# A change to a kernel

A Trainium2 kernel in raw Bass. Each change is traced through the code before it is run; then its result is given, and at the end why.

## The inputs

From the reference program:

~~~python
kernel_name = 'mk_gnn_resnorm_d1_gnn_r8_4a25e2'
_drawn_inputs = setup_inputs
def setup_inputs(seed: int=0):
    np.random.seed(seed)
    _w = jnp.asarray
    def _rec_inputs():
        import jax
        import jax.numpy as jnp
        _gk = jax.random.key(seed)
        x = -0.0005121 + 1.001 * jax.random.normal(jax.random.fold_in(_gk, 1), (12500, 64), jnp.float32)
        src = jax.random.randint(jax.random.fold_in(_gk, 2), (400000,), 0, 12500, jnp.int32)
        dst = jnp.minimum((12500 * jax.random.uniform(jax.random.fold_in(_gk, 3), (400000,)) ** 2.0).astype(jnp.int32), 99999)
        _o = jnp.argsort(dst, stable=True)
        src = src[_o]
        dst = dst[_o]
        edge_attr_64 = -8.16379e-05 + 0.999858 * jax.random.normal(jax.random.fold_in(_gk, 12), (400000, 64), jnp.float32)
        return (x, src, dst, edge_attr_64)
    x, src, dst, edge_attr_64 = _rec_inputs()
    def _L0_gnn_setup():
        import jax, jax.numpy as jnp
        import numpy as np
        N_NODES = 6250
        N_EDGES = 200000
        HID = 64
        key = jax.random.key(seed)
        ks = jax.random.split(key, 8)
        node_feat = jax.random.normal(ks[0], (N_NODES, HID), dtype=jnp.float32)
        edge_feat = jax.random.normal(ks[1], (N_EDGES, HID), dtype=jnp.float32)
        src = jax.random.randint(ks[2], (N_EDGES,), 0, N_NODES, dtype=jnp.int32)
        dst = jax.random.randint(ks[3], (N_EDGES,), 0, N_NODES, dtype=jnp.int32)
        s1 = 1.0 / np.sqrt(HID)
        s2 = 1.0 / np.sqrt(2 * HID)
        W1 = jax.random.uniform(ks[4], (HID, 2 * HID), jnp.float32, -s1, s1)
        b1 = jax.random.uniform(ks[5], (2 * HID,), jnp.float32, -s1, s1)
        W2 = jax.random.uniform(ks[6], (2 * HID, HID), jnp.float32, -s2, s2)
        b2 = jax.random.uniform(ks[7], (HID,), jnp.float32, -s2, s2)
        return {'node_feat': node_feat, 'edge_feat': edge_feat, 'src': src, 'dst': dst, 'W1': W1, 'b1': b1, 'W2': W2, 'b2': b2}
    _L0_gnn_all = _L0_gnn_setup()
    _L0_gnn_in = {k: v for k, v in _L0_gnn_all.items() if k in ('W1', 'b1', 'W2', 'b2')}
    del _L0_gnn_all
    return {'x': x, 'src': src, 'dst': dst, 'edge_attr_64': edge_attr_64, 'L0_gnn_W1': _L0_gnn_in['W1'], 'L0_gnn_b1': _L0_gnn_in['b1'], 'L0_gnn_W2': _L0_gnn_in['W2'], 'L0_gnn_b2': _L0_gnn_in['b2']}
def setup_inputs(seed=0):
    import zlib
    import numpy as np
    out = dict(_drawn_inputs(seed))
    spreads = {}
    factors = {'L0_gnn_b1': 3.143}
    for name, (base, spread) in spreads.items():
        noise = np.random.default_rng([zlib.crc32(name.encode()), seed]).standard_normal(out[name].shape)
        drawn = base * np.exp(spread * noise) if base else spread * noise
        out[name] = jnp.asarray(drawn.astype(out[name].dtype))
    for name, factor in factors.items():
        out[name] = (out[name] * factor).astype(out[name].dtype)
    return out
~~~

## The kernel

This version passes the check below. Parts that the changes do not touch are left out, as marked.

~~~python
import math
import numpy as np
from collections import namedtuple
from contextlib import ExitStack
import concourse.bass as bass
from concourse import mybir
P = 128
LN_EPS = 1e-5
PARTS = 3
TOP = 256
CROWS = 90
SLOT = 12
FINE = 16
RARE = 1e-7
PACE = 7.4
Unit = namedtuple("Unit", "first width nodes block row passes")
Slot = namedtuple("Slot", "group col n width key_cols pieces")
Piece = namedtuple("Piece", "unit at cols opens closes")
def rare_above(mean, cap):
    if mean >= cap:
        return False
    term, total, k = math.exp(-mean + (cap + 1) * math.log(mean) - math.lgamma(cap + 2)), 0.0, cap + 1
    while term > 1e-30:
        total, k = total + term, k + 1
        term *= mean / k
    return total <= RARE
def plan(n_nodes, n_edges, counted, hi):
    before = lambda n: n_edges * math.sqrt(min(n, n_nodes) / n_nodes)
    spread = lambda e: math.sqrt(e * (1 - e / n_edges))
    end = 1
    while before(end) - 5.5 * spread(before(end)) < counted:
        end += 1
    def runs(n, w):
        d, t = before(n + w) - before(n), 1
        while not rare_above(d, P * t - (FINE - 1)):
            t += 1
        return t
    units, windows, n, block, row, made = [], [], 0, 0, 0, 0
    while n < end:
        best = None
        for w, nodes in ((1, 5), (2, 4), (3, 3), (4, 4)):
            ts = [runs(n + k * w, w) for k in range(nodes // w)]
            cost = sum(t * (85 + 86 * w) for t in ts) / nodes
            if best is None or cost < best[0]:
                best = cost, w, nodes, ts
        _, w, nodes, ts = best
        if units and made % P and units[-1].width != w and set(units[-1].passes) == {1} == set(ts):
            w = units[-1].width
            nodes = w * min(-made % P, {1: 5, 2: 2, 3: 1, 4: 1}[w])
            ts = [runs(n + k * w, w) for k in range(nodes // w)]
            assert set(ts) == {1}
        made += sum(ts)
        if row + nodes > P:
            block, row = block + 1, 0
        units.append(Unit(n, w, nodes, block, row, tuple(ts)))
        n, row = n + nodes, row + nodes
    passes = []
    for u, unit in enumerate(units):
        own = [(unit.first + k * unit.width, j) for k, t in enumerate(unit.passes) for j in range(t)]
        for i, (b, j) in enumerate(own):
            passes.append((u, (b - unit.first) * hi, unit.width, i == 0, i + 1 == len(own)))
            windows.append((b, unit.width, j))
    slots, at = [], 0
    while at < len(passes):
        width, n = passes[at][2], 1
        while (at + n < len(passes) and (at + n) % P and passes[at + n][2] == width and n < SLOT
               and (n + 1) * width <= SLOT):
            n += 1
        pieces = []
        for k in range(n):
            u, col, _, first, last = passes[at + k]
            if not pieces or pieces[-1].unit != u:
                pieces.append(Piece(u, k, [], first, False))
            pieces[-1].cols.append(col)
            pieces[-1] = pieces[-1]._replace(closes=last)
        slots.append(Slot(at // P, at % P, n, width, width * hi, pieces))
        at += n
    groups = -(-at // P)
    ranges = []
    for g in range(groups):
        low, high = windows[g * P][0], windows[min(at, g * P + P) - 1][0]
        a = math.floor((before(low) - 5.5 * spread(before(low))) / FINE) - 1
        b = math.ceil((before(high) + 5.5 * spread(before(high))) / FINE) + 1
        ranges.append((max(0, a), min(counted // FINE, b)))
    return units, slots, windows, ranges
def narrow_chunks(n_nodes, n_edges, chunk, wide, most):
    before = lambda n: n_edges * math.sqrt(min(n, n_nodes) / n_nodes)
    count = 0
    while count < most:
        at = chunk * (count + 1)
        node = math.ceil(n_nodes * ((at + 5.5 * math.sqrt(at * (1 - at / n_edges))) / n_edges) ** 2)
        mean = before(node + wide) - before(node + 1)
        tail = mean - chunk
        if tail <= 0 or math.exp(-tail * tail / (2 * mean)) > RARE:
            break
        count += 1
    return count
def in_sixteens(rows):
    return (0, rows // 16 * 16), (rows // 16 * 16, rows)
def within(value, top):
    return value if isinstance(value, int) else value.with_bounds(min_val=0, max_val=top)
def timeline(units, slots, groups, gathered, counted):
    cost = [x.n * (67 + 51 * x.width) + 290 for x in slots]
    S, total = len(slots), sum(cost)
    FIRST, LAST = 45.0, 20.0 + PACE * gathered
    begin, run = [], 0
    for c in cost:
        begin.append(FIRST + (LAST - FIRST) * run / total)
        run += c
    chunk = (LAST - 20.0) / gathered
    gathers_at = [[] for _ in range(S + 1)]
    s = 0
    for g in range(5 * gathered):
        while s < S and begin[s] < 20.0 + chunk * g / 5:
            s += 1
        gathers_at[s].append(divmod(g, 5))
    pairs = [(20.0 + chunk * (k + 2) + 5.0, "gather", k) for k in range(0, gathered - 1, 2)]
    pairs += [(42.0 + (LAST - 42.0) * (i + 1.) / counted, "count", i) for i in range(0, counted - 1, 2)]
    pairs.sort()
    jobs_at = [[] for _ in range(S + 1)]
    s = 0
    for q in range(0, len(pairs), 2):
        while s < S and begin[s] < pairs[min(q + 1, len(pairs) - 1)][0]:
            s += 1
        for k, (_, kind, i) in enumerate(pairs[q:q + 2], q):
            jobs_at[s] += [(2 * k, kind, i), (2 * k + 1, kind, i + 1)]
    kind, i = ("gather", gathered - 1) if gathered % 2 else ("count", counted - 1)
    jobs_at[S].append((2 * len(pairs), kind, i))
    return gathers_at, jobs_at
def build(nc, x, src, dst, edge_attr, w1, b1, w2, b2, out):
    f32, i32, i16, bf16 = mybir.dt.float32, mybir.dt.int32, mybir.dt.int16, mybir.dt.bfloat16
    f16 = mybir.dt.float16
    ALU, ACT, AX = mybir.AluOpType, mybir.ActivationFunctionType, mybir.AxisListType
    N, D = x.shape
    E = src.shape[0]
    HID = w1.shape[1]
    TILES = 5
    CHUNK = P * TILES
    NCH = E // CHUNK
    ROWS = NCH // TILES
    ROW = TILES * CHUNK
    RT = TILES * TILES
    CCH = CROWS * TILES
    GCH = NCH - CCH
    assert NCH % 2 == 1
    COUNTED = CCH * CHUNK
    assert NCH * CHUNK == E and ROWS * TILES == NCH and ROWS <= P
    SHIFT = 6
    WIN = 1 << SHIFT
    NWIN = -(-N // WIN)
    SLIM = WIN // 2
    NARROW_ROWS = narrow_chunks(N, E, CHUNK, SLIM, CCH) // TILES
    width_of = lambda kind, i: SLIM if kind == "count" and (i | 1) < NARROW_ROWS * TILES else WIN
    HI = -(-N // P)
    LOG_P = P.bit_length() - 1
    FH = 8
    FN = FH * P
    FB = N // FN
    FREST = HI - FB * FH
    LAST = N - (HI - 1) * P
    AGG = max(HI * P, N + WIN)
    assert FB % 2 == 0 and FREST == 2 and FREST * P <= 512
    FINES = ROW // FINE
    CFINE = CROWS * FINES
    UNITS, SLOTS, WINDOWS, RANGES = plan(N, E, COUNTED, HI)
    NU, NS, GROUPS = len(UNITS), len(SLOTS), len(RANGES)
    BLOCKS = UNITS[-1].block + 1
    assert UNITS[-1].first + UNITS[-1].nodes <= N and BLOCKS >= 4 and GROUPS <= P
    SPAN = max(b - a for a, b in RANGES)
    REC = 3 * FINE
    RUN = P // FINE
    PAD = max(0, max(RANGES[r // P][1] + RUN * j + RUN for r, (_, _, j) in enumerate(WINDOWS)) - CFINE)
    assert PAD <= 5 * P
    DENSE = [u for u, x in enumerate(UNITS) if max(x.passes) * P > TOP]
    single = lambda g: len({(w, j) for _, w, j in WINDOWS[g * P:g * P + P]}) == 1 and all(
        n - m == w for (m, w, _), (n, _, _) in zip(WINDOWS[g * P:g * P + P], WINDOWS[g * P + 1:g * P + P]))
    LISTED = next(g for g in range(GROUPS) if all(single(k) for k in range(g, GROUPS)))
    LIST = LISTED * P
    EVEN = [(a, b) for a in range(LISTED, GROUPS) for b in range(a + 1, GROUPS + 1)
# ... lines 180 to 182 left out
    BLOCK_UNITS = [[u for u, x in enumerate(UNITS) if x.block == b] for b in range(BLOCKS)]
    BLOCK_ROWS = [sum(UNITS[u].nodes for u in us) for us in BLOCK_UNITS]
    BLOCK_NODE = [UNITS[us[0]].first for us in BLOCK_UNITS]
    UNIT_END = {p.unit: s for s, x in enumerate(SLOTS) for p in x.pieces if p.closes}
    BLOCK_END = [UNIT_END[us[-1]] for us in BLOCK_UNITS]
    PIECES = [(s, k) for s, x in enumerate(SLOTS) for k in range(len(x.pieces))]
    SLOT_PIECES = [sum(len(x.pieces) for x in SLOTS[:s + 1]) for s in range(NS)]
    UNIT_PIECES = {SLOTS[s].pieces[k].unit: n + 1 for n, (s, k) in enumerate(PIECES)}
    EVICTED = []
# ... lines 192 to 196 left out
    EVICTION = {u: (k, i) for k, us in enumerate(EVICTED) for i, u in enumerate(us)}
    GROUP_FIRST = [next(s for s, x in enumerate(SLOTS) if x.group == g) for g in range(GROUPS)]
    GROUP_LAST = [max(s for s, x in enumerate(SLOTS) if x.group == g) for g in range(GROUPS)]
    GATHERS_AT, JOBS_AT = timeline(UNITS, SLOTS, GROUPS, GCH, CCH)
    PLACE = {(kind, i): place for jobs in JOBS_AT for place, kind, i in jobs}
    at_slots = lambda pairs: {s: [g for t, g in pairs if t == s] for s in {t for t, _ in pairs}}
    EARLY_GROUPS = 2
    later = range(EARLY_GROUPS, GROUPS)
    VISITS = [s for s in range(NS) if JOBS_AT[s]]
    TABLE_AT = {g: max([s for s in VISITS if GROUP_FIRST[g] - 11 < s < GROUP_FIRST[g] - 4] + [max(0, GROUP_FIRST[g] - 11)])
                for g in later}
    SEARCH_LOAD = at_slots([(max(0, TABLE_AT[g] - 13), g) for g in later])
    SEARCH = at_slots([(max(0, TABLE_AT[g] - 6), g) for g in later])
    SUBTRACT = at_slots([(max(0, TABLE_AT[g] - 1), g) for g in later])
    TURN_TABLE = at_slots([(TABLE_AT[g], g) for g in later])
    MULTIPLY, ADD_PARTS, TURN_SUMS, ADD_SUMS = {}, {}, {}, {}
# ... lines 213 to 218 left out
        to = min(s0 + n + 3, NS)
        calm = [t for t in range(to, NS) if not any(k in TURN_TABLE for k in range(t, t + 4))]
        to = ([t for t in calm if t in VISITS and t < to + 6] + calm[:1] + [NS])[0]
        TURN_SUMS.setdefault(to, []).append(b)
        ADD_SUMS.setdefault(min(to + 3, NS), []).append(b)
    XC = PARTS * D + 1
    LAG = 4
    assert all(JOBS_AT[s][0][0] % LAG == 0 for s in VISITS)
    OSLOTS = 4
    RING = 3
    TABLES = 3
    GSLOTS, XSLOTS, CSLOTS = 5, 5, 6
# ... lines 231 to 236 left out
    record_dram = nc.dram_tensor("edge_records", (CFINE + PAD, REC), i16, kind="Internal").ap()
    most_dram = nc.dram_tensor("fine_most", (CFINE,), i16, kind="Internal").ap()
    chunk_dram = nc.dram_tensor("chunk_rows", (2, NCH), i32, kind="Internal").ap()
    with ExitStack() as ctx:
        def sb(name, shape, dt=f32):
            return ctx.enter_context(nc.sbuf_tensor(name, shape, dt))
        def sem(name):
            return ctx.enter_context(nc.semaphore(name))
# ... lines 245 to 261 left out
        gmsg = sb("gmsg", [P, GSLOTS * TILES * D])
        xmsg = sb("xmsg", [P, XSLOTS * TILES * D])
        onehot = [sb(f"onehot{s}", [P, 2 * TILES * WIN]) for s in range(OSLOTS)]
        oh_lo = [sb(f"oh_lo{k}", [P, SLOT * P], bf16) for k in range(RING)]
# ... lines 266 to 283 left out
        w1_sb = sb("w1_sb", [P, HID])
        w2_sb = sb("w2_sb", [HID, D])
        b1_sb = sb("b1_sb", [HID, 1])
        b2_all = sb("b2_all", [P, D])
        eps = sb("eps", [P, 1])
        less_top = sb("less_top", [P, 1])
        zero = sb("zero", [P, 1])
        below_half = sb("below_half", [P, 1])
        ones_f = sb("ones_f", [P, 1])
        signs = sb("signs", [P, 3])
        signs_row = sb("signs_row", [1, 4])
        redo_i = sb("redo_i", [1, 1], i32)
        extra_row, least_row = (counts[0][0:1, 2 * k * NCH:2 * (k + 1) * NCH].bitcast(i32) for k in range(2))
        dst_i, src_i, rel = (lists[0:ROWS, k * ROW:(k + 1) * ROW] for k in range(3))
        dst_i, src_i = dst_i.bitcast(i32), src_i.bitcast(i32)
        stage = x_parts[0:ROWS, 0:HI * PARTS * D].bitcast(f32)
        src_f, hi = stage[:, 0:ROW], stage[0:CROWS, ROW:2 * ROW]
        record_out = counts[0][0:CROWS, 0:FINES * REC].bitcast(f32).rearrange("t (b k) -> t b k", k=REC // 2)
        pad_out = onehot[0][:, 0:5 * REC // 2]
        node_list, run_list = (counts[1][0:1, k * LIST:(k + 1) * LIST].bitcast(i16) for k in range(2))
        assert 2 * LIST <= HI * P - 2 * D and LISTED <= ROWS
        list_i = [onehot[1][0:LISTED, k * P // 2:(k + 1) * P // 2].bitcast(i16) for k in range(2)]
        list_f = [onehot[1][0:LISTED, (k + 1) * P:(k + 2) * P] for k in range(2)]
        XH = HI // 2
        x_all = counts[1][:, :].bitcast(f32)
        assert HI * P == 2 * HI * D
        x_half = [x_all[:, h * XH * D:(h + 1) * XH * D] for h in range(2)]
        x_cols = x_parts[:, :].rearrange("p (h c) -> p h c", c=XC)
        x_part = lambda h, k: x_cols[:, h * XH:(h + 1) * XH, k * D:(k + 1) * D]
        arena = x_parts[:, 0:HI * PARTS * D].bitcast(f32)
        hid = [arena[:, FN * k:FN * (k + 1)] for k in range(2)]
        view = lambda k: arena[:, 2 * FN + FH * D * k:2 * FN + FH * D * (k + 1)].rearrange("p (h f) -> p h f", h=FH)
        res, cen, sq, outb, x_res = ([view(2 * m + k) for k in range(2)] for m in range(5))
        assert 2 * FN + 10 * FH * D <= HI * PARTS * D // 2
        tot, var, std, rstd = ([keys[k][:, m * FH:(m + 1) * FH] for k in range(2)] for m in range(4))
        win_start = oh_lo[0][:, 0:2 * NWIN].bitcast(f32)
        counted_ps = ctx.enter_context(nc.psum_tensor("counted_ps", [P, 2048], f32))
        count_ps = [counted_ps[:, 1024 * k:1024 * k + 1024] for k in range(2)]
        unit_ps = [counted_ps[:, 512 * (k % 2 * 2 + i):512 * (k % 2 * 2 + i) + 512] for k, i in EVICTION.values()]
        chunk_ps = [ctx.enter_context(nc.psum_tensor(f"chunk_ps{k}", [P, 512], f32)) for k in range(2)]
        iota_ps = chunk_ps[1]
        key_pairs, lo_pairs, node_ps = iota_ps[:, 0:2 * HI], iota_ps[:, 2 * HI:2 * HI + P // 2], iota_ps[:, 384:384 + WIN]
        key_ps, lo_ps = key_pairs.bitcast(f16), lo_pairs.bitcast(f16)
        pair_ps = [chunk_ps[0][:, WIN * k:WIN * (k + 1)] for k in range(2)]
        sums_ps = ctx.enter_context(nc.psum_tensor("sums_ps", [P, 512], f32))
        turn_ps = ctx.enter_context(nc.psum_tensor("turn_ps", [P, 512], f32))
        consts_made, lists_made, idents_made = sem("consts_made"), sem("lists_made"), sem("idents_made")
        evens_made = sem("evens_made")
        dst_in, src_in, weights_in, x_in = sem("dst_in"), sem("src_in"), sem("weights_in"), sem("x_in")
        lists_moved, list_read, list_turned, list_kept = (sem("lists_moved"), sem("list_read"), sem("list_turned"),
                                                          sem("list_kept"))
        step, most_made, rel_made, records_made, chunk_made = (sem("step"), sem("most_made"), sem("rel_made"),
                                                               sem("records_made"), sem("chunk_made"))
        src_copied, src_scaled, wide_seen = sem("src_copied"), sem("src_scaled"), sem("wide_seen")
        turned = {n: sem(f"turned_{n}") for n in ("idx", "rel")}
        taken = {n: sem(f"taken_{n}") for n in ("idx", "rel")}
        most_out, records_out, chunk_out_done, chunk_rows_in = (sem("most_out"), sem("records_out"), sem("chunk_out_done"),
                                                                sem("chunk_rows_in"))
        x_pad, x_ones = sem("x_pad"), sem("x_ones")
        parted = [[sem(f"parted{h}_{k}") for k in range(PARTS)] for h in range(2)]
        rest = [sem("rest0"), sem("rest1")]
        biased = sem("biased")
        agg_zeroed, degrees_zeroed, over_zeroed = sem("agg_zeroed"), sem("degrees_zeroed"), sem("over_zeroed")
        most_in = [sem("most_in0"), sem("most_in1")]
        searched, run_ready = sem("searched"), sem("run_ready")
        records_in = [sem("records_in0"), sem("records_in1")]
        keys_ready, tables_turned, tables_copied = sem("keys_ready"), sem("tables_turned"), sem("tables_copied")
        slot_made, piece_used, iotas_set = sem("slot_made"), sem("piece_used"), sem("iotas_set")
        unit_kept, unit_checked = sem("unit_kept"), sem("unit_checked")
        block_summed, sums_copied, sums_turned = sem("block_summed"), sem("sums_copied"), sem("sums_turned")
        degrees_kept, parts_added = sem("degrees_kept"), sem("parts_added")
        cin = [sem(f"cin{s}") for s in range(CSLOTS)]
        gin = [sem(f"gin{s}") for s in range(GSLOTS)]
        gathered = [sem(f"gathered{s}") for s in range(XSLOTS)]
        marked, summed, added = sem("marked"), sem("summed"), sem("added")
        signs_made, signs_summed, redo_step, redo_known = (sem("signs_made"), sem("signs_summed"), sem("redo_step"),
                                                           sem("redo_known"))
        redo_in, redo_gathered, redo_marked = sem("redo_in"), sem("redo_gathered"), sem("redo_marked")
        redo_summed, redo_added = sem("redo_summed"), sem("redo_added")
        redo_done, redo_iota = sem("redo_done"), sem("redo_iota")
        x_res_in = [sem("x_res_in0"), sem("x_res_in1")]
        (hid_summed, hid_ready, y_summed, res_ready, tot_ready, cen_ready, sq_ready, var_ready, std_ready, rstd_ready,
         out_ready) = (sem(n) for n in ("hid_summed", "hid_ready", "y_summed", "res_ready", "tot_ready", "cen_ready",
                                        "sq_ready", "var_ready", "std_ready", "rstd_ready", "out_ready"))
        stored = [sem("stored0"), sem("stored1")]
        block = ctx.enter_context(nc.Block())
        in_chunk = lambda a: a.rearrange("t (s p j) -> t s j p", s=TILES, j=TILES)
        TURNED = {"idx": (in_chunk(src_f), [count_ps[0][:, 0:512], count_ps[0][:, 512:1024]], 4),
                  "rel": (in_chunk(rel), [chunk_ps[0], sums_ps], 4)}
        def turns(name):
            _, banks, per = TURNED[name]
            for g, k in enumerate(range(0, RT, per)):
                n = min(per, RT - k)
                yield k, n, banks[g % 2][:, 0:n * ROWS].rearrange("p (k t) -> p k t", k=n)
        NTURNS = {name: len(list(turns(name))) for name in TURNED}
        ADDED = {}
        half_of = lambda key: key[1] % 2 if key[0] == "chunk" else 0
        for s in range(NS + 1):
            for place, _, _ in JOBS_AT[s]:
                if place >= LAG:
                    ADDED["chunk", place - LAG] = len(ADDED) + 1
            if s == NS:
                for place in range(NCH - LAG, NCH):
                    ADDED["chunk", place] = len(ADDED) + 1
            for b in ADD_SUMS.get(s, []):
                ADDED["block", b] = len(ADDED) + 1
        ALL_ADDED = len(ADDED)
        assert ALL_ADDED == NCH + BLOCKS
        ADDED_BEFORE, latest = {}, [0, 0]
        for key, number in ADDED.items():
            ADDED_BEFORE[key], latest[half_of(key)] = latest[half_of(key)], number
        LISTS = 0
        runs_of = []
        for r, (b, w, j) in enumerate(WINDOWS):
            if j == 0:
                t = 1
                while r + t < len(WINDOWS) and WINDOWS[r + t][2] == t:
                    t += 1
                if r >= LIST:
                    break
                if runs_of and runs_of[-1][2:] == (w, t):
                    runs_of[-1] = runs_of[-1][0], runs_of[-1][1] + 1, w, t
                else:
                    runs_of.append((r, 1, w, t))
        NLISTS, EVENS = 2 * len(runs_of), len(EVEN) + 1
        CONSTS = 10
        assert sum(n * t for _, n, _, t in runs_of) == LIST
        @block.sync
        def _(sp):
            for to, of, done in ((src_i, src_v, src_in), (dst_i, dst_v, dst_in)):
                for a, b in in_sixteens(ROWS):
                    sp.dma_start(to[a:b, :], of[a:b, :]).then_inc(done, 16)
            def load_gathered(k):
                s = k % GSLOTS
                sp.dma_start(gmsg[:, s * TILES * D:(s + 1) * TILES * D], edge_v[CCH + k]).then_inc(gin[s], 16)
            def load_counted(i):
                s = i % CSLOTS
                sp.dma_start(cmsg[:, s * TILES * D:(s + 1) * TILES * D], edge_v[i]).then_inc(cin[s], 16)
            def load_most(g):
                a, b = RANGES[g]
                if g >= 2:
                    sp.wait_ge(searched, g - 1)
                sp.dma_start(most_b[g % 2][:, 0:b - a],
                             most_dram[a:b].rearrange("(o n) -> o n", o=1).broadcast_to([P, b - a])).then_inc(most_in[g % 2], 16)
            sp.wait_ge(consts_made, 1)
            sp.dma_start(record_dram[CFINE:CFINE + PAD, :].rearrange("(a b) k -> a (b k)", b=1),
                         pad_out[0:PAD, 0:REC // 2].bitcast(i16)).then_inc(records_out, 16)
# ... lines 431 to 467 left out
                        sp.wait_ge(summed, place + 1)
                        if kind == "gather":
                            load_gathered(after)
                        else:
                            load_counted(after)
            def load_x(b, k):
                sp.dma_start(x_res[k], x_v[:, bass.ds(within(b * FH, (FB - 1) * FH), FH), :]).then_inc(x_res_in[k], 16)
            sp.wait_ge(block_summed, BLOCKS)
            load_x(0, 0)
            load_x(1, 1)
            sp.wait_ge(redo_known, 1)
            redo = sp.value_load(redo_i[0:1, 0:1], min_val=0, max_val=1)
            sp.wait_ge(chunk_out_done, 16)
            with sp.If(0 < redo):
                for k, row in enumerate((extra_row, least_row)):
                    sp.dma_start(row, chunk_dram[k:k + 1, :]).then_inc(chunk_rows_in, 16)
                with sp.Fori(1, NCH + 1) as after:
                    c = (after - 1).with_bounds(min_val=0, max_val=NCH - 1)
                    sp.wait_ge(redo_done, after)
                    sp.dma_start(gmsg[:, 0:TILES * D], edge_v[c]).then_inc(redo_in, 16)
                    sp.dma_start(idx_redo[:, :], src_c[c]).then_inc(redo_in, 16)
            def store(b, k):
                sp.wait_ge(out_ready, b + 1)
                sp.dma_start(out_v[:, bass.ds(within(b * FH, (FB - 1) * FH), FH), :], outb[k]).then_inc(stored[k], 16)
            with sp.Fori(0, FB - 2, 2) as b:
                for k in range(2):
                    sp.wait_ge(res_ready, b + (k + 1))
                    load_x(b + (k + 2), k)
                    store(b + k, k)
            sp.wait_ge(res_ready, FB - 1)
            sp.dma_start(x_res[0][:, 0, :], x_v[:, HI - 2, :]).then_inc(x_res_in[0], 16)
            sp.dma_start(x_res[0][0:LAST, 1, :], x[(HI - 1) * P:, :]).then_inc(x_res_in[0], 16)
            store(FB - 2, 0)
            store(FB - 1, 1)
            sp.wait_ge(out_ready, FB + 1)
            sp.dma_start(out_v[:, HI - 2, :], outb[0][:, 0, :]).then_inc(stored[0], 16)
            sp.dma_start(out[(HI - 1) * P:, :], outb[0][0:LAST, 1, :]).then_inc(stored[0], 16)
            sp.wait_ge(stored[0], 16 * (FB // 2 + 2))
            sp.wait_ge(stored[1], 16 * (FB // 2))
        @block.gpsimd
        def _(pool):
            nc.gpsimd.memset(pad_out, 1.0e7).then_inc(consts_made, 1)
            nc.gpsimd.memset(ident[:, :], 0.0).then_inc(idents_made, 1)
            pool.wait_ge(idents_made, 1)
            nc.gpsimd.affine_select(out=ident[:, :], in_=ident[:, :], compare_op=ALU.not_equal, fill=1.0, base=0,
                                    pattern=[[-1, P]], channel_multiplier=1).then_inc(idents_made, 1)
            def iota(to, pattern, base, done, by_row=0):
                nc.gpsimd.iota(to, pattern=pattern, base=base, channel_multiplier=by_row,
                               allow_small_or_imprecise_dtypes=True).then_inc(done, 1)
            nc.gpsimd.memset(zeros_b[:, :], 0.0).then_inc(consts_made, 1)
            nc.gpsimd.memset(below_half[:, :], -(P - 1) / (2.0 * P)).then_inc(consts_made, 1)
            iota(iota_row[:, :], [[1, WIN]], 0, consts_made)
            iota(iota_key[:, :], [[1, 4 * HI]], 1, consts_made)
            iota(iota_lo[:, :], [[1, P]], 0, consts_made)
            nc.gpsimd.memset(ones_b[:, :], 1.0).then_inc(consts_made, 1)
            nc.gpsimd.memset(eps[:, :], LN_EPS).then_inc(consts_made, 1)
            nc.gpsimd.memset(less_top[:, :], -float(TOP)).then_inc(consts_made, 1)
            nc.gpsimd.memset(zero[:, :], 0.0).then_inc(consts_made, 1)
            for r, n, w, t in runs_of:
                iota(node_list[:, r:r + n * t], [[w, n], [0, t]], WINDOWS[r][0], lists_made)
                iota(run_list[:, r:r + n * t], [[0, n], [RUN, t]], 0, lists_made)
            for a, b in EVEN:
                iota(node_t[:, a:b], [[P * WINDOWS[a * P][1], b - a]], WINDOWS[a * P][0], evens_made, WINDOWS[a * P][1])
            nc.gpsimd.memset(run_t[:, LISTED:], 0.0).then_inc(evens_made, 1)
            nc.gpsimd.memset(ones_f[:, :], 1.0).then_inc(signs_made, 1)
            nc.gpsimd.memset(signs[:, :], 0.0).then_inc(signs_made, 1)
            nc.gpsimd.memset(degrees[:, :], 0.0).then_inc(degrees_zeroed, 1)
            nc.gpsimd.memset(over[:, len(DENSE):], 0.0).then_inc(over_zeroed, 1)
            nc.gpsimd.memset(x_all[:, (HI - 1) * D:], 0.0).then_inc(x_pad, 1)
            def gather(k, j):
                t = k % XSLOTS
                if j == 0 and k >= XSLOTS:
                    pool.wait_ge(summed, PLACE["gather", k - XSLOTS] + 1)
                at, of = t * TILES + j, k * TILES + j
                pool.indirect_dma_start(xmsg[:, at * D:(at + 1) * D], None, x,
                                        bass.IndirectOffsetOnAxis(ap=idx_t[:, of:of + 1], axis=0)
                                        ).then_inc(gathered[t], 16)
            def load_records(g):
                pool.wait_ge(run_ready, g + 1)
                pool.wait_ge(records_out, 48)
                if g >= 2:
                    pool.wait_ge(tables_turned, g - 1)
                pool.indirect_dma_start(records[g % 2][:, :], None, record_dram,
                                        bass.IndirectOffsetOnAxis(ap=run_at[g % 2][:, 0:1], axis=0)
                                        ).then_inc(records_in[g % 2], 16)
            pool.wait_ge(taken["idx"], NTURNS["idx"])
            for s in range(NS + 1):
                for g in SEARCH.get(s - 3, []):
                    load_records(g)
                for k, j in GATHERS_AT[s]:
                    gather(k, j)
                    if (k, j) == (2, 4):
                        for g in range(EARLY_GROUPS):
                            load_records(g)
            pool.wait_ge(redo_known, 1)
            redo = pool.value_load(redo_i[0:1, 0:1], min_val=0, max_val=1)
            with pool.If(0 < redo):
                nc.gpsimd.iota(win_start, pattern=[[WIN, NWIN]], base=0, channel_multiplier=0,
                               allow_small_or_imprecise_dtypes=True).then_inc(redo_iota, 1)
                with pool.Fori(32, 32 * NCH + 1, 32) as due:
                    pool.wait_ge(consts_made, CONSTS)
                    pool.wait_ge(redo_in, due)
                    for j in range(TILES):
                        pool.indirect_dma_start(gmsg[:, j * D:(j + 1) * D], None, x,
                                                bass.IndirectOffsetOnAxis(ap=idx_redo[:, j:j + 1], axis=0),
                                                compute_op=ALU.add).then_inc(redo_gathered, 16)
            def normalize(b, k, n=FH, first=False):
                pool.wait_ge(rstd_ready, b + 1)
                if not first:
                    pool.wait_ge(stored[k], b * 8 - 8 * k)
                nc.gpsimd.tensor_tensor(outb[k][:, 0:n, :], cen[k][:, 0:n, :],
                                        rstd[k][:, 0:n].unsqueeze(2).broadcast_to([P, n, D]),
                                        ALU.mult).then_inc(out_ready, 1)
            def bias(b, k, n=FH):
                pool.wait_ge(x_res_in[k], b * 8 + (16 - 8 * k) if n == FH else b * 8 + 32)
                nc.gpsimd.tensor_tensor(x_res[k][:, 0:n, :], x_res[k][:, 0:n, :],
                                        b2_all[:, :].unsqueeze(1).broadcast_to([P, n, D]), ALU.add).then_inc(biased, 1)
            pool.wait_ge(weights_in, 80)
            bias(0, 0)
            bias(1, 1)
            bias(2, 0)
            normalize(0, 0, first=True)
            bias(3, 1)
            normalize(1, 1, first=True)
            with pool.Fori(2, FB - 2, 2) as b:
                for k in range(2):
                    bias(b + (k + 2), k)
                    normalize(b + k, k)
            bias(FB, 0, FREST)
            normalize(FB - 2, 0)
            normalize(FB - 1, 1)
            normalize(FB, 0, FREST)
        @block.scalar
        def _(act):
            act.wait_ge(consts_made, CONSTS)
            nc.scalar.copy(lists[:, 3 * ROW:], zeros_b[:, 0:1].broadcast_to([P, AGG - 3 * ROW])).then_inc(agg_zeroed, 1)
            act.wait_ge(src_in, 32)
            nc.scalar.activation(hi, src_i[0:CROWS, :], ACT.Identity, bias=below_half[0:CROWS, 0:1],
                                 scale=1.0 / P).then_inc(src_scaled, 1)
            nc.scalar.copy(src_f, src_i).then_inc(src_copied, 1)
            def part(h, k):
                if k == 0:
                    act.wait_ge(x_in, 32)
                else:
                    act.wait_ge(rest[h], k)
                nc.scalar.copy(x_part(h, k),
                               x_half[h].rearrange("p (h f) -> p h f", h=XH)).then_inc(parted[h][k], 1)
            for g, (k, n, ps) in enumerate(turns("idx")):
                act.wait_ge(turned["idx"], g + 1)
                nc.scalar.copy(idx_t[:, :].rearrange("p (t k) -> p k t", k=RT)[:, k:k + n, :],
# ... lines 618 to 625 left out
            def copy_tables(g):
                act.wait_ge(tables_turned, g + 1)
                if g >= TABLES:
                    act.wait_ge(slot_made, GROUP_LAST[g - TABLES] + 1)
                nc.scalar.activation(tables[g % TABLES][:, :, :], turn_ps[:, 0:2 * P].unsqueeze(2).broadcast_to([P, 2 * P, 2]),
                                     ACT.Relu, bias=zero[:, 0:1]).then_inc(tables_copied, 1)
# ... lines 632 to 660 left out
            def keep_degrees(b):
                n = BLOCK_ROWS[b]
                act.wait_ge(block_summed, b + 1)
                if b == 0:
                    act.wait_ge(degrees_zeroed, 1)
                nc.scalar.copy(degrees[0:n, b:b + 1], sums_ps[0:n, XC - 1:XC]).then_inc(degrees_kept, 1)
# ... lines 667 to 680 left out
            def relu(b, k, n=FH, first=False):
                act.wait_ge(hid_summed, b + 1)
                if not first:
                    act.wait_ge(y_summed, b - 1)
                nc.scalar.activation(hid[k][:, 0:n * P], count_ps[k][:, 0:n * P], ACT.Relu,
                                     bias=b1_sb[:, 0:1]).then_inc(hid_ready, 1)
            def square(b, k, n=FH):
                act.wait_ge(cen_ready, b + 1)
                nc.scalar.activation(sq[k][:, 0:n, :], cen[k][:, 0:n, :], ACT.Square).then_inc(sq_ready, 1)
            def root(b, k, n=FH):
                act.wait_ge(var_ready, b + 1)
                nc.scalar.activation(std[k][:, 0:n], var[k][:, 0:n], ACT.Sqrt, bias=eps[:, 0:1],
                                     scale=1.0 / D).then_inc(std_ready, 1)
# ... lines 694 to 708 left out
        def _(dve):
            chain = [0]
            def link(ins):
                chain[0] += 1
                ins.then_inc(step, 1)
                dve.wait_ge(step, chain[0])
# ... lines 715 to 739 left out
            def search(g):
                a, b = RANGES[g]
                dve.wait_ge(most_in[g % 2], 16 * (g // 2 + 1))
                nc.vector.tensor_scalar(less_b[:, 0:b - a], most_b[g % 2][:, 0:b - a], node_t[:, g:g + 1], 0.0, ALU.is_lt,
                                        ALU.add, accum_out=found[g % 2][:, 0:1]).then_inc(searched, 1)
                dve.wait_ge(searched, g + 1)
                if g >= 2:
                    dve.wait_ge(records_in[g % 2], 16 * (g // 2))
                nc.vector.scalar_tensor_tensor(out=run_at[g % 2][:, :], in0=found[g % 2][:, :], scalar=float(a),
                                               in1=run_t[:, g:g + 1], op0=ALU.add, op1=ALU.add).then_inc(run_ready, 1)
            def subtract(g):
                dve.wait_ge(records_in[g % 2], 16 * (g // 2 + 1))
                if g >= 2:
                    dve.wait_ge(tables_turned, g - 1)
                low = records[g % 2][:, :].bitcast(f16).rearrange("p (b k) -> p b k", k=REC)[:, :, 2 * FINE:REC]
                nc.vector.tensor_copy(lows[g % 2][:, :].rearrange("p (b e) -> p b e", e=FINE), low).then_inc(keys_ready, 1)
                of = records[g % 2][:, :].bitcast(f32).rearrange("p (b k) -> p b k", k=REC // 2)[:, :, 0:FINE]
                nc.vector.tensor_scalar(keys[g % 2][:, :].rearrange("p (b e) -> p b e", e=FINE), of, node_key[:, g:g + 1],
                                        float(8 * HI), ALU.subtract, ALU.min).then_inc(keys_ready, 1)
# ... lines 759 to 782 left out
            def mark(pair):
                (place, kind, i), n = pair[0], len(pair) * TILES
                c, w = i if kind == "count" else CCH + i, width_of(kind, i)
                if place >= 2 * OSLOTS:
                    dve.wait_ge(summed, place - 2 * OSLOTS + 2)
                nc.vector.tensor_tensor(
                    onehot[place // 2 % OSLOTS][:, 0:n * w].rearrange("p (j n) -> p j n", j=n),
                    node_ps[:, 0:w].unsqueeze(1).broadcast_to([P, n, w]),
                    rel_t[:, c * TILES:c * TILES + n].unsqueeze(2).broadcast_to([P, n, w]),
                    ALU.is_equal).then_inc(marked, 1)
            JOB = {place: (kind, i) for jobs in JOBS_AT for place, kind, i in jobs}
            at_regs = {kind: [[dve.alloc_register(f"at_{kind}{h}{k}") for k in range(TILES)] for h in range(2)]
                       for kind in ("gather", "count")}
            def load_offsets(quad):
                for _, kind, i in quad:
                    if i % TILES == 0:
                        row = (i if kind == "count" else CCH + i) // TILES
                        dve.load(at_regs[kind][i // TILES % 2], chunk_out[row:row + 1, 1, :])
            def add(place):
                kind, i = JOB[place]
                at = dve.snap(at_regs[kind][i // TILES % 2][i % TILES], min_val=0, max_val=N - 1)
                before = ADDED_BEFORE["chunk", place]
                dve.wait_ge(summed, min(place | 3, NCH - 1) + 1)
                if before:
                    dve.wait_ge(added, before)
                w = width_of(kind, i)
                to = halves[place % 2][:, bass.ds(at, w)]
                nc.vector.tensor_tensor(to, to, pair_ps[place // 2 % 2][place % 2 * D:(place % 2 + 1) * D, 0:w],
                                        ALU.add).then_inc(added, 1)
            def add_parts(b):
                n = BLOCK_ROWS[b]
                part = lambda k: sums_ps[0:n, k * D:(k + 1) * D]
                dve.wait_ge(block_summed, b + 1)
                dve.wait_ge(degrees_kept, b + 1)
                if b:
                    dve.wait_ge(sums_turned, b)
                nc.vector.tensor_copy(sums[0:n, :], part(0)).then_inc(parts_added, 1)
                dve.wait_ge(parts_added, 2 * b + 1)
                nc.vector.tensor_tensor(sums[0:n, :], sums[0:n, :], part(1), ALU.add).then_inc(parts_added, 1)
                dve.wait_ge(parts_added, 2 * b + 2)
                nc.vector.tensor_tensor(sums[0:n, :], sums[0:n, :], part(2), ALU.add).then_inc(sums_copied, 1)
            def add_sums(b):
                n, first = BLOCK_ROWS[b], BLOCK_NODE[b]
                dve.wait_ge(sums_turned, b + 1)
                if ADDED_BEFORE["block", b]:
                    dve.wait_ge(added, ADDED_BEFORE["block", b])
                to = halves[0][:, first:first + n]
                nc.vector.tensor_tensor(to, to, turn_ps[0:D, 256:256 + n], ALU.add).then_inc(added, 1)
# ... lines 831 to 846 left out
            def take_part(h, k):
                dve.wait_ge(parted[h][k], 1)
                left = x_half[h].rearrange("p (h f) -> p h f", h=XH)
                nc.vector.tensor_tensor(left, left, x_part(h, k), ALU.subtract).then_inc(rest[h], 1)
# ... lines 851 to 923 left out
            def center(b, k, n=FH):
                dve.wait_ge(y_summed, b + 1)
                dve.wait_ge(biased, b + 1)
                y = chunk_ps[k][:, 0:n * D].rearrange("p (h f) -> p h f", h=n)
                nc.vector.tensor_tensor(res[k][:, 0:n, :], y, x_res[k][:, 0:n, :], ALU.add).then_inc(res_ready, 1)
                dve.wait_ge(res_ready, b + 1)
                nc.vector.tensor_reduce(tot[k][:, 0:n], res[k][:, 0:n, :], axis=AX.X, op=ALU.add).then_inc(tot_ready, 1)
                dve.wait_ge(tot_ready, b + 1)
                nc.vector.scalar_tensor_tensor(
                    out=cen[k][:, 0:n, :], in0=tot[k][:, 0:n].unsqueeze(2).broadcast_to([P, n, D]),
                    scalar=-1.0 / D, in1=res[k][:, 0:n, :], op0=ALU.mult, op1=ALU.add).then_inc(cen_ready, 1)
            def variance(b, k, n=FH):
                dve.wait_ge(sq_ready, b + 1)
                nc.vector.tensor_reduce(var[k][:, 0:n], sq[k][:, 0:n, :], axis=AX.X, op=ALU.add).then_inc(var_ready, 1)
            def invert(b, k, n=FH):
                dve.wait_ge(std_ready, b + 1)
                nc.vector.reciprocal(rstd[k][:, 0:n], std[k][:, 0:n]).then_inc(rstd_ready, 1)
            def recenter(b, k, n=FH):
                dve.wait_ge(out_ready, b - 1)
                center(b, k, n)
            center(0, 0)
            center(1, 1)
            with dve.Fori(0, FB - 2, 2) as b:
                for k in range(2):
                    variance(b + k, k)
                    invert(b + k, k)
                    recenter(b + (k + 2), k)
            variance(FB - 2, 0)
            invert(FB - 2, 0)
            recenter(FB, 0, FREST)
            variance(FB - 1, 1)
            invert(FB - 1, 1)
            variance(FB, 0, FREST)
            invert(FB, 0, FREST)
        @block.tensor
        def _(pe):
            pe.wait_ge(idents_made, 2)
            def turn(name):
                flat, _, _ = TURNED[name]
                for g, (k, n, ps) in enumerate(turns(name)):
                    if g >= 2:
                        pe.wait_ge(taken[name], g - 1)
                    for i in range(n):
                        s, j = divmod(k + i, TILES)
                        tr = nc.tensor.transpose(ps[:, i, :], flat[0:ROWS, s, j, :], ident[0:ROWS, 0:ROWS])
                    tr.then_inc(turned[name], 1)
            pe.wait_ge(src_copied, 1)
            turn("idx")
            pe.wait_ge(list_read, 2)
            for k in range(2):
                tr = nc.tensor.transpose(turn_ps[:, k * P:k * P + LISTED], list_f[k], ident[0:LISTED, 0:LISTED])
            tr.then_inc(list_turned, 1)
            pe.wait_ge(rel_made, 1)
            turn("rel")
            pe.wait_ge(list_kept, 3)
            def turn_table(g, added_sums=0):
                pe.wait_ge(keys_ready, 2 * g + 2)
                pe.wait_ge(idents_made, 3)
                if g:
                    pe.wait_ge(tables_copied, g)
                if added_sums:
                    pe.wait_ge(added, added_sums)
                nc.tensor.transpose(turn_ps[:, 0:P], keys[g % 2][:, :], ident[:, :])
                nc.tensor.matmul(turn_ps[:, P:2 * P], lows[g % 2][:, :], ident_h[:, :], start=True, stop=True).then_inc(tables_turned, 1)
            for g in range(EARLY_GROUPS):
                turn_table(g)
            pe.wait_ge(taken["rel"], NTURNS["rel"])
            pe.wait_ge(taken["idx"], NTURNS["idx"])
            def rows_of(place, kind, i):
                if kind == "count":
                    s = i % CSLOTS
                    pe.wait_ge(cin[s], 16 * (i // CSLOTS + 1))
                    return [cmsg[:, s * TILES * D:(s + 1) * TILES * D]]
                s, t = i % GSLOTS, i % XSLOTS
                pe.wait_ge(gin[s], 16 * (i // GSLOTS + 1))
                pe.wait_ge(gathered[t], 16 * TILES * (i // XSLOTS + 1))
                return [gmsg[:, s * TILES * D:(s + 1) * TILES * D], xmsg[:, t * TILES * D:(t + 1) * TILES * D]]
            def products(pair):
                first = pair[0][0]
                if first >= 4 and first % 4 == 0:
                    pe.wait_ge(added, ADDED["chunk", first - 1])
                pe.wait_ge(marked, first // 2 + 1)
                rows = [rows_of(*job) for job in pair]
                steps = [[(of, j) for of in parts for j in range(TILES)] for parts in rows]
                for n in range(max(len(x) for x in steps)):
                    for half, (place, kind, i) in enumerate(pair):
                        if n < len(steps[half]):
                            (of, j), w = steps[half][n], width_of(kind, i)
                            mm = nc.tensor.matmul(pair_ps[place // 2 % 2][half * D:(half + 1) * D, 0:w], of[:, j * D:(j + 1) * D],
                                                  onehot[place // 2 % OSLOTS][:, (half * TILES + j) * w:(half * TILES + j + 1) * w], start=(n == 0),
                                                  stop=(n + 1 == len(steps[half])))
                mm.then_inc(summed, len(pair))
            def count_piece(s, k):
                slot, piece = SLOTS[s], SLOTS[s].pieces[k]
                if k == 0:
                    pe.wait_ge(slot_made, s + 1)
                u = piece.unit
                eviction, bank = EVICTION[u]
                if piece.opens and not bank and eviction >= 2:
                    pe.wait_ge(unit_kept, eviction - 1)
                    for v in EVICTED[eviction - 2]:
                        if v in DENSE:
                            pe.wait_ge(unit_checked, DENSE.index(v) + 1)
                for i, col in enumerate(piece.cols):
                    n = piece.at + i
                    mm = nc.tensor.matmul(unit_ps[u][:, col:col + slot.key_cols],
                                          oh_lo[s % RING][:, n * P:(n + 1) * P],
                                          oh_key[s % RING][:, n * slot.key_cols:(n + 1) * slot.key_cols],
                                          start=(piece.opens and i == 0), stop=False, skip_group_check=True)
                mm.then_inc(piece_used, 1)
            def multiply(b, h0, h1):
                n = BLOCK_ROWS[b]
                if h0 == 0:
                    for h in range(2):
                        pe.wait_ge(parted[h][PARTS - 1], 1)
                    pe.wait_ge(x_ones, 1)
                    pe.wait_ge(unit_kept, EVICTION[BLOCK_UNITS[b][-1]][0] + 1)
                    if b:
                        pe.wait_ge(sums_copied, b)
                        pe.wait_ge(degrees_kept, b)
                for h in range(h0, h1):
                    mm = nc.tensor.matmul(sums_ps[0:n, 0:XC], counts[b % 2][:, h * P:h * P + n],
                                          x_parts[:, h * XC:(h + 1) * XC], start=(h == 0), stop=(h == HI - 1))
                if h1 == HI:
                    mm.then_inc(block_summed, 1)
            def turn_sums(b, tables_due):
                n = BLOCK_ROWS[b]
                pe.wait_ge(sums_copied, b + 1)
                pe.wait_ge(tables_copied, tables_due)
                if b:
                    pe.wait_ge(added, ADDED["block", b - 1])
                nc.tensor.matmul(turn_ps[0:D, 256:256 + n], sums[0:n, :], ident[0:n, 0:n], start=True, stop=True).then_inc(sums_turned, 1)
            tables_due, last_turned = EARLY_GROUPS, None
            for s in range(NS + 1):
                for k in range(0, len(JOBS_AT[s]), 2):
                    products(JOBS_AT[s][k:k + 2])
                late = {b for b, _, _ in MULTIPLY.get(s, [])}
                for b in TURN_SUMS.get(s, []):
                    if b not in late:
                        turn_sums(b, tables_due)
                        last_turned = b
                for g in TURN_TABLE.get(s, []):
                    turn_table(g, 0 if last_turned is None else ADDED["block", last_turned])
                    tables_due = g + 1
                parts = len(SLOTS[s].pieces) if s < NS else 1
                for k in range(parts):
                    if s < NS:
                        count_piece(s, k)
                    for b, h0, h1 in MULTIPLY.get(s, []):
                        if h0 + (h1 - h0) * k // parts < h0 + (h1 - h0) * (k + 1) // parts:
                            multiply(b, h0 + (h1 - h0) * k // parts, h0 + (h1 - h0) * (k + 1) // parts)
                for b in TURN_SUMS.get(s, []):
                    if b in late:
                        turn_sums(b, tables_due)
            pe.wait_ge(weights_in, 80)
# ... lines 1079 to 1102 left out
            def hidden(b, k, n=FH, first=False):
                if not first:
                    pe.wait_ge(hid_ready, b - 1)
                for o in range(0, n * P, 512):
                    m = min(512, n * P - o)
                    mm = nc.tensor.matmul(count_ps[k][:, o:o + m], w1_sb[:, :], lists[:, bass.ds(within(b * FN + o, AGG - m), m)],
                                          start=True, stop=True)
                mm.then_inc(hid_summed, 1)
            def project(b, k, n=FH, first=False):
                pe.wait_ge(hid_ready, b + 1)
                if not first:
                    pe.wait_ge(res_ready, b - 1)
                for i in range(n):
                    mm = nc.tensor.matmul(chunk_ps[k][:, i * D:(i + 1) * D], hid[k][:, i * P:(i + 1) * P], w2_sb[:, :],
                                          start=(i == 0), stop=(i == n - 1), skip_group_check=True)
                mm.then_inc(y_summed, 1)
# ... lines 1119 to 1132 left out
INPUTS = ["x", "src", "dst", "edge_attr_64", "L0_gnn_W1", "L0_gnn_b1", "L0_gnn_W2", "L0_gnn_b2"]
def kernel(**inputs):
# ... lines 1135 to 1138 left out
    for name in INPUTS:
        a = np.ascontiguousarray(inputs[name])
        arrays[f"in_{name}"] = a
        args.append(nc.dram_tensor(f"in_{name}", a.shape, mybir.dt.from_np(a.dtype), kind="ExternalInput").ap())
    shape = inputs["x"].shape
    args.append(nc.dram_tensor("out_nodes", shape, mybir.dt.float32, kind="ExternalOutput").ap())
# ... lines 1145 to 1148 left out
~~~

## The check

Each version is built for the chip and then run in the instruction-level simulator with its race detector on. The run must end, and the outputs must be finite and agree with the reference within bounds. A version can fail by a data race, a semaphore race, a deadlock, NaN or inf, wrong values, a read of memory that it has not written, or a refusal by the build. The simulator fills memory that was never written with NaN and refuses most reads of bytes that still belong to an earlier tile.

## Change 1, to the kernel above

~~~diff
--- before.py
+++ after.py
@@ -13,6 +13,7 @@
 FINE = 16
 RARE = 1e-7
 PACE = 7.4
+IN_FLIGHT = 3
 Unit = namedtuple("Unit", "first width nodes block row passes")
 Slot = namedtuple("Slot", "group col n width key_cols pieces")
 Piece = namedtuple("Piece", "unit at cols opens closes")
@@ -538,6 +539,10 @@
                 t = k % XSLOTS
                 if j == 0 and k >= XSLOTS:
                     pool.wait_ge(summed, PLACE["gather", k - XSLOTS] + 1)
+                late = k * TILES + j - IN_FLIGHT
+                if late >= 0:
+                    c, done = divmod(late, TILES)
+                    pool.wait_ge(gathered[c % XSLOTS], 16 * (c // XSLOTS * TILES + done + 1))
                 at, of = t * TILES + j, k * TILES + j
                 pool.indirect_dma_start(xmsg[:, at * D:(at + 1) * D], None, x,
                                         bass.IndirectOffsetOnAxis(ap=idx_t[:, of:of + 1], axis=0)
~~~

### Trace

1. Hunk one adds the module constant `IN_FLIGHT = 3`. Hunk two adds, inside `gather(k, j)` on the GpSimd queue, a wait on `gathered[c % XSLOTS]` for `16 * (c // XSLOTS * TILES + done + 1)`, placed between the slot-reuse wait on `summed` and the `indirect_dma_start`. It touches the five semaphores `gathered[0..4]`; no buffer, bank, shape or DMA operand changes.

2. Names. `late`, `c` and `done` are locals of `gather`. The `done` of `iota` is a parameter of another function, and the `late` set in the tensor block is separate. `c` and `done` come from `divmod(late, TILES)` with `TILES = 5`. Nothing is shadowed that `gather` reads later.

3. Counts. `CHUNK` = 640 and `NCH` = 400000 / 640 = 625, so `CCH` = 450 and `GCH` = 175. Gather number n = 5k + j increments `gathered[k % 5]` by 16. Before chunk c, its slot has had c // 5 chunks of five gathers. The threshold is thus the sum up to and including gather `late`, provided completions are taken in order.
   - First trips: n = 0, 1, 2 give `late` below 0, so no wait. n = 3 gives `late` 0: `gathered[0]` >= 16.
   - Middle: k = 5, j = 0 gives n = 25, `late` 22, c = 4, `done` 2: `gathered[4]` >= 48.
   - Last: k = 174, j = 4 gives n = 874, `late` 871, c = 174, `done` 1: `gathered[4]` >= 16 * (170 + 2) = 2752.

4. Can a wait ask for more than is issued? At n = 3, three gathers have been issued on `gathered[0]`, for up to 48. At n = 25, `gathered[4]` has five issued, for 80 against 48. At the last, 170 + 4 are issued, for 2784 against 2752. Every target is owed only by gathers already issued earlier on the queue, and those need nothing later from GpSimd. A cycle through `summed` or `load_records` would need an unissued gather to fill the count, and none is needed. No deadlock arises.

5. Which increments can fill the count? At n = 3, gathers 0, 1 and 2 were issued back to back from `gather(0, 0)`, `gather(0, 1)`, `gather(0, 2)`, each with `.then_inc(gathered[t], 16)`, t = 0, and no wait between them. The wait asks for 16 of a possible 48. Does anything make those 16 belong to gather 0? The Trainium skill, on DMA semaphores, says a DMA's 16 is a set of +1 writes from engines that finish independently, and that two DMAs in flight on one semaphore can let a wait pass before the earlier has landed. Issue on the same queue does not order completions. So gather 1's or 2's increments can supply part of the 16. The suspicion stands.

6. Does the ambiguity recur? n = 4 waits for `gathered[0]` >= 32 after gathers 0 to 3 were issued, so gathers 2 and 3 can contribute. At n = 25, gathers 23 and 24 also add to `gathered[4]`. At n = 27, `late` is 24 and the target 80 is everything issued on `gathered[4]`, since 25 and 26 go to `gathered[0]`; that one is exact. At n = 26, `late` 23 asks for 64 while gather 24 may supply some. Three of every five waits are ambiguous: those for `done` 0, 1 and 2 have two younger gathers on the semaphore, while `done` 3 has one younger gather, so the correct figure is four of five; only `done` 4 is exact.

7. Is this form already used? `rows_of` waits for `16 * TILES * (i // XSLOTS + 1)`, the whole sum of a chunk, and reuse of the slot waits for `summed`. So all increments issued up to then are required. `records_out` at 48, `weights_in` at 80 and `redo_in` at 32 per trip likewise ask for full sums. The new wait is the printed code's first partial sum on a semaphore shared by DMAs in flight.

8. Data effects. `xmsg` slices are disjoint per j, the reuse guard on `summed` stays, and PE still waits for the full chunk. An early pass of the new wait only loosens the throttle, so values, memory reads and bounds are unchanged. The new waits can only delay the later `load_records`, whose consumers wait on `records_in`.

9. Weighing. Data, values, space and progress look sound. What remains is a wait at n = 3 that increments of different outstanding DMAs can meet, certain in program structure on every run and before any gathered chunk is used. The forecast is a semaphore race; the residual doubt is whether the detector treats gathers of one GpSimd queue as ordered.

Verdict before the run: it fails with a semaphore race (chance of passing: 12 in 100).

### Result

The version failed with a semaphore race.

~~~text
SemaphoreRace: Pool (I-1563) waits for semaphore $172 gathered0 >= 16, which can be met by Pool (I-1554) (incremented it to 16) and also by Pool (I-1560) (incremented it to 48): on hardware the wait may pass after either.
~~~

## Trying a fix

Step 5 found it: `gathered0 >= 16` is its n = 3 wait. I-1554 fits gather 0, and I-1560, reaching 48, gather 2. The repair keeps outstanding gathers on separate semaphores, so `gathered` is indexed by j, and `rows_of` asks all five, preserving `IN_FLIGHT`.

~~~diff
--- before.py
+++ after.py
@@ -356,5 +356,5 @@
         cin = [sem(f"cin{s}") for s in range(CSLOTS)]
         gin = [sem(f"gin{s}") for s in range(GSLOTS)]
-        gathered = [sem(f"gathered{s}") for s in range(XSLOTS)]
+        gathered = [sem(f"gathered{s}") for s in range(TILES)]
         marked, summed, added = sem("marked"), sem("summed"), sem("added")
         signs_made, signs_summed, redo_step, redo_known = (sem("signs_made"), sem("signs_summed"), sem("redo_step"),
@@ -543,9 +543,9 @@
                 if late >= 0:
                     c, done = divmod(late, TILES)
-                    pool.wait_ge(gathered[c % XSLOTS], 16 * (c // XSLOTS * TILES + done + 1))
+                    pool.wait_ge(gathered[done], 16 * (c + 1))
                 at, of = t * TILES + j, k * TILES + j
                 pool.indirect_dma_start(xmsg[:, at * D:(at + 1) * D], None, x,
                                         bass.IndirectOffsetOnAxis(ap=idx_t[:, of:of + 1], axis=0)
-                                        ).then_inc(gathered[t], 16)
+                                        ).then_inc(gathered[j], 16)
             def load_records(g):
                 pool.wait_ge(run_ready, g + 1)
@@ -1002,5 +1002,6 @@
                 s, t = i % GSLOTS, i % XSLOTS
                 pe.wait_ge(gin[s], 16 * (i // GSLOTS + 1))
-                pe.wait_ge(gathered[t], 16 * TILES * (i // XSLOTS + 1))
+                for j in range(TILES):
+                    pe.wait_ge(gathered[j], 16 * (i + 1))
                 return [gmsg[:, s * TILES * D:(s + 1) * TILES * D], xmsg[:, t * TILES * D:(t + 1) * TILES * D]]
             def products(pair):
~~~

Gather n + 5 is the next on gather n's semaphore, and GpSimd has waited for gather n before issuing n + 3. Its increment is therefore ordered after those counted by both the GpSimd and the PE wait. Each semaphore ends at 16 * 175 = 2800, as before. Every wait names gathers already reachable, so no deadlock is added. The small risk is a left-out line that also uses `gathered`. Chance of passing: 91 in 100.

The patched version passed the check.

The run confirms that the simulator reports no race and the outputs stay within bounds; the patched version was not run on a chip. The patch cures the fault. It keeps the limit of three gathers in flight and gives up no part of the change, though PE now makes five waits per gathered chunk instead of one. The four edits were run only together. No other printed place shows the same slip.

## Why change 1 failed

The rule comes from the DMA page of the Trainium skill. A DMA's 16 is made of +1 writes from engines that finish independently, so a partial sum over several DMAs in flight does not say which one landed.

The passing kernel also put several gathers on one semaphore. Its PE wait asks for `16 * TILES * (i // XSLOTS + 1)`, everything issued by then on that slot's semaphore, because the wait on `summed` holds back the slot's next chunk.

On a chip the wait really could pass early, but the printed code shows no harm: it only limits how many gathers are in flight, while PE still waits for whole chunks (not run).

The trace in hindsight. The forecast was right, and step 5 decided it. The counts in steps 3 and 4 recompute: 48 against 80, and 2752 against 2784. Step 6 first says "Three of every five waits are ambiguous" and corrects itself to four of five, for `done` 0 to 3. Step 7 says `records_out` at 48 and `weights_in` at 80 "likewise ask for full sums". Only one `records_out` increment of 16 is printed and none of `weights_in`, so that rests on left-out lines. The result settles step 9's doubt for this wait: the detector does not take the increments that gathers issued on one GpSimd queue make on one semaphore as ordered. The patched version gets that order from a wait for gather n before gather n + 5, the next one on its semaphore, is issued.

To carry over. When a wait is added to limit DMAs in flight on a shared semaphore, compare its target with the sum of all increments that are not ordered after the wait. If it is smaller, each increment left over must be ordered after the ones that the wait counts, as the patched version orders gather n + 5 after gather n. Otherwise a younger DMA can supply the count: wait for the whole sum, order the younger DMA after the counted ones, or put the DMAs in flight together on separate semaphores.
